# A change to a kernel

A Trainium2 kernel in Tile for eight cores. Each change is traced through the code before it is run; then its result is given, and at the end why.

## The inputs

From the reference program:

~~~python
kernel_name = 'mk_seq_postln_d1_jaxref_r4_8d1ddb'
~~~

The reference program's inputs, by name, type and shape, before any split over the cores:

~~~text
L0_attn_x: bfloat16 [4, 1024, 512]
L0_attn_Wq: bfloat16 [512, 1024]
L0_attn_Wk: bfloat16 [512, 256]
L0_attn_Wv: bfloat16 [512, 256]
L0_attn_Wo: bfloat16 [1024, 512]
L0_attn_lambda_q1: bfloat16 [32]
L0_attn_lambda_k1: bfloat16 [32]
L0_attn_lambda_q2: bfloat16 [32]
L0_attn_lambda_k2: bfloat16 [32]
L0_attn_gn_w: bfloat16 [1024]
L0_attn_gn_b: bfloat16 [1024]
L0_ffn_W_up: bfloat16 [2048, 512]
L0_ffn_W_gate: bfloat16 [2048, 512]
L0_ffn_W_down: bfloat16 [512, 2048]
~~~

## The kernel

This version passes the check below. Lines that stand in the diff are not repeated here, as marked.

~~~python
# ... lines 1 to 16 stand in the diff
    return {
        "L0_attn_Wq": (None, j),
        "L0_attn_Wk": (None, j),
        "L0_attn_Wv": (None, j),
        "L0_attn_gn_w": (j,),
        "L0_attn_gn_b": (j,),
        "L0_ffn_W_up": (r, None),
        "L0_ffn_W_gate": (r, None),
        "L0_ffn_W_down": (None, r),
    }
def _tables():
# ... lines 28 to 41 stand in the diff
    out = outs[0]
    cossin_np, rotid_np, blk_np = _tables()
    cs_d = nc.inline_tensor(cossin_np, name="cs_tab")
    ri_d = nc.inline_tensor(rotid_np, name="ri_tab")
    bo_d = nc.inline_tensor(blk_np, name="bo_tab")
    with (
        tc.tile_pool(name="const", bufs=1) as cp,
        tc.tile_pool(name="big", bufs=5) as bp,
# ... lines 50 to 166 stand in the diff
            nc.vector.tensor_scalar(out=sc[:], in0=pw[:, 0:3], scalar1=1e-8, scalar2=None, op0=ALU.add)
            th = cp.tile([128, 2, 3], F32, name="wth")
            nc.vector.tensor_scalar(out=th[:, 0, :], in0=sc[:], scalar1=0.5, scalar2=None, op0=ALU.mult)
            nc.vector.tensor_scalar(out=th[:, 1, :], in0=sc[:], scalar1=-0.5, scalar2=None, op0=ALU.mult)
# ... lines 171 to 253 stand in the diff
            pg = psM.tile([128, 512], F32, tag="m", name=f"pg{b}")
            nc.tensor.matmul(pg[:, 0:4], lhsT=bones[:], rhs=mv[:].rearrange("p a b -> p (a b)"), start=True, stop=True)
            gs = cp.tile([128, 2, 2], F32, name=f"gs{b}")
            nc.vector.tensor_copy(out=gs[:].rearrange("p a b -> p (a b)"), in_=pg[:, 0:4])
            gv = cp.tile([128, 2], F32, name=f"gv{b}")
            nc.vector.tensor_tensor(out=gv[:], in0=gs[:, :, 0], in1=gs[:, :, 0], op=ALU.mult)
            nc.vector.tensor_tensor(out=gv[:], in0=gs[:, :, 1], in1=gv[:], op=ALU.subtract)
            nc.vector.tensor_scalar(out=gv[:], in0=gv[:], scalar1=1e-5, scalar2=None, op0=ALU.add)
            nc.gpsimd.tensor_tensor(out=gv[:], in0=gv[:], in1=neghalf[:], op=ALU.pow)
            ga = cp.tile([128, 2], F32, name=f"ga{b}")
            nc.vector.tensor_tensor(out=ga[:], in0=gv[:], in1=gn08[:, 0, :], op=ALU.mult)
# ... lines 265 to 271 stand in the diff
                    in0=OT[:, blk, :].rearrange("p (r t) -> p r t", r=8),
# ... lines 273 to 283 stand in the diff
            mv = wp.tile([128, 2], F32, tag="lnmv", name=f"lnmv{nm}")
            nc.vector.bn_aggr(out=mv[:], in_=st[:])
            rs = wp.tile([128, 1], F32, tag="lnrs", name=f"lnrs{nm}")
# ... lines 287 to 339 stand in the diff
~~~

## The check

Each version is built for the chip and then run in the instruction-level simulator with its race detector on. The run must end, and the outputs must be finite and agree with the reference within bounds. A version can fail by a data race, a semaphore race, a deadlock, NaN or inf, wrong values, a read of memory that it has not written, or a refusal by the build. The simulator fills memory that was never written with NaN and refuses most reads of bytes that still belong to an earlier tile. Tile gives a tile its slot at its first write; tiles of one tag take their slots in the order in which the code first writes them, while other ready work may be reordered; a deadlock over slots is found when the kernel is built.

## Change 1, to the kernel above

~~~diff
--- before.py
+++ after.py
@@ -1,16 +1,21 @@
 import math
+import ml_dtypes
 import numpy as np
 import concourse.bass as bass
 import concourse.tile as tile
 from concourse import mybir
 BF = mybir.dt.bfloat16
 F32 = mybir.dt.float32
+I32 = mybir.dt.int32
 ACT = mybir.ActivationFunctionType
 ALU = mybir.AluOpType
 AX = mybir.AxisListType
+ENG = mybir.EngineType
 GROUP = [list(range(8))]
 T = 1024
 SCALE = 1.0 / math.sqrt(32.0)
+RL_LO = 1e-30
+RL_HI = 1e20
 def input_shard_spec():
     j = ("core_b", "hbm")
     r = ("core_a", "core_b", "hbm")
@@ -28,14 +33,15 @@
     d = np.arange(128) % 32
     inv = 1.0 / 10000.0 ** ((d // 2) * 2 / 32.0)
     ang = inv[:, None] * np.arange(T)[None, :]
-    cossin = np.concatenate([np.cos(ang), np.sin(ang)], axis=1).astype(np.float32)
+    cossin = np.concatenate([np.cos(ang), np.sin(ang)], axis=1)
     rot = np.zeros((128, 128), np.float32)
     for p in range(0, 128, 2):
         rot[p + 1, p] = -1.0
         rot[p, p + 1] = 1.0
     ident = np.eye(128, dtype=np.float32)
     blk = np.kron(np.eye(2), np.ones((64, 64))).astype(np.float32) / 64.0
-    return cossin, np.concatenate([rot, ident], axis=1), blk
+    bf = ml_dtypes.bfloat16
+    return cossin.astype(bf), np.concatenate([rot, ident], axis=1).astype(bf), blk
 def kernel(tc, ins, outs):
     nc = tc.nc
     x = ins["L0_attn_x"]
@@ -50,117 +56,153 @@
         tc.tile_pool(name="work", bufs=2) as wp,
         tc.tile_pool(name="psS", bufs=3, space=bass.MemoryType.PSUM) as psS,
         tc.tile_pool(name="psM", bufs=2, space=bass.MemoryType.PSUM) as psM,
+        tc.manual_schedule(engines={ENG.PE, ENG.Activation, ENG.Pool}),
     ):
         pid = nc.sync.partition_id()
-        xt = []
-        for b in range(2):
-            xb = bp.tile([128, 8, 512], BF, tag="big", name=f"x{b}")
-            xt.append(xb)
+        rotid = cp.tile([128, 256], BF, name="rotid")
+        nc.scalar.dma_start(out=rotid[:], in_=ri_d[:, :])
+        rot = rotid[:, 0:128]
+        ident = rotid[:, 128:256]
+        xt = [bp.tile([128, 8, 512], BF, tag="big", name="x0"), None]
         def load_x(b):
             src = x[bass.ds((pid // 4) * 2 + b, 1), :, :].rearrange("o (n p) d -> p (o n) d", p=128)
             for h in range(4):
                 nc.sync.dma_start(out=xt[b][:, 2 * h : 2 * h + 2, :], in_=src[:, 2 * h : 2 * h + 2, :])
-        load_x(0)
-        rotid = cp.tile([128, 256], BF, name="rotid")
-        nc.gpsimd.dma_start(out=rotid[:], in_=ri_d[:, :])
-        rot = rotid[:, 0:128]
-        ident = rotid[:, 128:256]
+        wk1 = cp.tile([128, 4, 64], BF, name="wk1")
+        nc.scalar.dma_start(out=wk1[:], in_=ins["L0_attn_Wk"][:, :].rearrange("(k p) f -> p k f", p=128))
         wq = cp.tile([128, 4, 256], BF, name="wq")
         nc.scalar.dma_start(out=wq[:], in_=ins["L0_attn_Wq"][:, :].rearrange("(k p) f -> p k f", p=128))
-        wk = cp.tile([128, 4, 2, 64], BF, name="wk")
-        for c in range(2):
-            nc.scalar.dma_start(out=wk[:, :, c, :], in_=ins["L0_attn_Wk"][:, :].rearrange("(k p) f -> p k f", p=128))
+        load_x(0)
+        cs = cp.tile([128, 2, T], BF, name="cs")
+        for h in range(2):
+            nc.sync.dma_start(out=cs[:, :, h * 512 : (h + 1) * 512], in_=cs_d[:, :].rearrange("p (c t) -> p c t", c=2)[:, :, h * 512 : (h + 1) * 512])
         wv = cp.tile([128, 4, 64], BF, name="wv")
-        nc.scalar.dma_start(out=wv[:], in_=ins["L0_attn_Wv"][:, :].rearrange("(k p) f -> p k f", p=128))
-        cs = cp.tile([128, 2 * T], BF, name="cs")
-        nc.gpsimd.dma_start(out=cs[:], in_=cs_d[:, :])
-        bones = cp.tile([128, 128], F32, name="bones")
-        nc.sync.dma_start(out=bones[:], in_=bo_d[:, :])
+        nc.sync.dma_start(out=wv[:], in_=ins["L0_attn_Wv"][:, :].rearrange("(k p) f -> p k f", p=128))
         wnat = bp.tile([128, 4, 1024], BF, tag="big", name="wnat")
         wu_n = wnat[:, 0, :].rearrange("p (n d) -> p n d", n=2)
         wg_n = wnat[:, 1, :].rearrange("p (n d) -> p n d", n=2)
         wd_n = wnat[:, 2, :].rearrange("p (n d) -> p n d", n=4)
-        nc.scalar.dma_start(out=wu_n, in_=ins["L0_ffn_W_up"][:, :].rearrange("(n p) d -> p n d", p=128))
-        nc.scalar.dma_start(out=wg_n, in_=ins["L0_ffn_W_gate"][:, :].rearrange("(n p) d -> p n d", p=128))
-        nc.scalar.dma_start(out=wd_n, in_=ins["L0_ffn_W_down"][:, :].rearrange("(n p) e -> p n e", p=128))
+        nc.sync.dma_start(out=wu_n, in_=ins["L0_ffn_W_up"][:, :].rearrange("(n p) d -> p n d", p=128))
+        nc.sync.dma_start(out=wg_n, in_=ins["L0_ffn_W_gate"][:, :].rearrange("(n p) d -> p n d", p=128))
+        nc.sync.dma_start(out=wd_n, in_=ins["L0_ffn_W_down"][:, :].rearrange("(n p) e -> p n e", p=128))
         lam4 = cp.tile([128, 4, 32], BF, name="lam4")
         for n, k in enumerate(("q1", "k1", "q2", "k2")):
             nc.sync.dma_start(out=lam4[:, n, :], in_=ins["L0_attn_lambda_" + k][None, :].to_broadcast([128, 32]))
+        xt[1] = bp.tile([128, 8, 512], BF, tag="big", name="x1")
+        load_x(1)
         gnwb = cp.tile([128, 2, 2], BF, name="gnwb")
         nc.sync.dma_start(out=gnwb[:, 0, :], in_=ins["L0_attn_gn_w"][:].rearrange("(b p) -> p b", p=128))
         nc.sync.dma_start(out=gnwb[:, 1, :], in_=ins["L0_attn_gn_b"][:].rearrange("(b p) -> p b", p=128))
-        load_x(1)
+        bones = cp.tile([128, 128], F32, name="bones")
+        nc.sync.dma_start(out=bones[:], in_=bo_d[:, :])
         wo = cp.tile([128, 8, 512], BF, name="wo")
-        nc.scalar.dma_start(out=wo[:], in_=ins["L0_attn_Wo"][:, :].rearrange("(k p) d -> p k d", p=128))
+        nc.sync.dma_start(out=wo[:], in_=ins["L0_attn_Wo"][:, :].rearrange("(k p) d -> p k d", p=128))
         xres = cp.tile([128, 4, 512], BF, name="xres")
         nc.sync.dma_start(out=xres[:], in_=x[:, bass.ds(pid * 128, 128), :].rearrange("b p d -> p b d"))
+        warm = cp.tile([128, 512], BF, name="warm")
+        nc.vector.memset(warm[:], 0.0)
         neghalf = cp.tile([128, 2], F32, name="neghalf")
         nc.gpsimd.memset(neghalf[:], -0.5)
-        lprod = cp.tile([128, 2, 32], F32, name="lprod")
-        nc.vector.tensor_tensor(out=lprod[:], in0=lam4[:, 0:4:2, :], in1=lam4[:, 1:4:2, :], op=ALU.mult)
-        lsum = cp.tile([128, 2], F32, name="lsum")
-        nc.vector.tensor_reduce(out=lsum[:], in_=lprod[:], axis=AX.X, op=ALU.add)
-        lexp = cp.tile([128, 2], F32, name="lexp")
-        nc.scalar.activation(out=lexp[:], in_=lsum[:], func=ACT.Exp)
-        nlam = cp.tile([128, 1], F32, name="nlam")
-        nc.vector.tensor_tensor(out=nlam[:], in0=lexp[:, 1:2], in1=lexp[:, 0:1], op=ALU.subtract)
-        nc.vector.tensor_scalar(out=nlam[:], in0=nlam[:], scalar1=-0.2, scalar2=None, op0=ALU.add)
-        gn08 = cp.tile([128, 2, 2], F32, name="gn08")
-        nc.vector.tensor_scalar(out=gn08[:], in0=gnwb[:], scalar1=0.8, scalar2=None, op0=ALU.mult)
-        qk = {}
-        vaug = {}
-        def project(b, evac_act):
+        onesf = cp.tile([128, 128], F32, name="onesf")
+        nc.gpsimd.memset(onesf[:], 1.0 / (2048 * 512))
+        one1 = cp.tile([128, 1], F32, name="one1")
+        nc.gpsimd.memset(one1[:], 1.0)
+        vaug = []
+        for b in range(2):
+            va = cp.tile([128, 8, 65], BF, name=f"va{b}")
+            nc.gpsimd.memset(va[:, :, 64:65], 1.0)
+            vaug.append(va)
+        wk = cp.tile([128, 4, 2, 64], BF, name="wk")
+        for c in range(2):
+            nc.vector.tensor_copy(out=wk[:, :, c, :], in_=wk1[:])
+        pwarm = psS.tile([128, 2, 512], F32, tag="S", name="pwarm")
+        for n in range(10):
+            nc.tensor.matmul(pwarm[:, n % 2, :], lhsT=warm[:, 0:128], rhs=warm[:], start=True, stop=True)
+        qk = [cp.tile([128, 3, T], BF, name=f"qr{b}") for b in range(2)]
+        def project_units(b, dense):
             xT = bp.tile([128, 4, T], BF, tag="big", name=f"xT{b}")
-            for n in range(8):
+            qr, va = qk[b], vaug[b]
+            state = {}
+            def xpose(n):
                 pt = psM.tile([128, 4, 128], BF, tag="m", name=f"pt{b}_{n}")
                 for k in range(4):
                     nc.tensor.transpose(pt[:, k, :], xt[b][:, n, k * 128 : (k + 1) * 128], ident)
-                if evac_act and n % 2:
+                if dense and n % 2:
                     nc.scalar.copy(out=xT[:, :, n * 128 : (n + 1) * 128], in_=pt[:])
                 else:
                     nc.vector.tensor_copy(out=xT[:, :, n * 128 : (n + 1) * 128], in_=pt[:])
-            va = cp.tile([128, 8, 65], BF, name=f"va{b}")
-            nc.gpsimd.memset(va[:, :, 64:65], 1.0)
-            qr = cp.tile([128, 3, T], BF, name=f"qr{b}")
-            for h in range(2):
-                ts = slice(h * 512, (h + 1) * 512)
-                for blk in (2, 0, 1):
+            def proj(h, blk):
+                if dense:
                     pp = psS.tile([128, 2, 512], F32, tag="S", name=f"pp{b}{h}{blk}")
+                    dst, rdst = pp[:, 0, :], pp[:, 1, :]
+                else:
+                    pp = psM.tile([128, 512], F32, tag="m", name=f"pp{b}{h}{blk}")
+                    dst, rdst = pp[:], None
+                for k in range(4):
+                    w = wk[:, k, :, :] if blk == 2 else wq[:, k, blk * 128 : (blk + 1) * 128]
+                    nc.tensor.matmul(dst, lhsT=w, rhs=xT[:, k, h * 512 : (h + 1) * 512], start=(k == 0), stop=(k == 3))
+                qs = wp.tile([128, 512], BF, tag="qs", bufs=3, name=f"qs{b}{h}{blk}")
+                if dense:
+                    nc.scalar.copy(out=qs[:], in_=dst)
+                else:
+                    nc.vector.tensor_copy(out=qs[:], in_=dst)
+                t1 = wp.tile([128, 512], BF, tag="t1", name=f"t1{b}{h}{blk}")
+                eng = nc.vector if dense else nc.gpsimd
+                eng.tensor_tensor(out=t1[:], in0=qs[:], in1=cs[:, 0, h * 512 : h * 512 + 512], op=ALU.mult)
+                state[h, blk] = (qs, t1, rdst)
+            def rope(h, blk):
+                qs, t1, pr = state.pop((h, blk))
+                if pr is None:
+                    prt = psM.tile([128, 512], F32, tag="m", name=f"pr{b}{h}{blk}")
+                    pr = prt[:]
+                nc.tensor.matmul(pr, lhsT=rot, rhs=qs[:], start=True, stop=True)
+                t2 = wp.tile([128, 512], BF, tag="t2", name=f"t2{b}{h}{blk}")
+                nc.vector.tensor_tensor(out=t2[:], in0=pr, in1=cs[:, 1, h * 512 : h * 512 + 512], op=ALU.mult)
+                nc.vector.tensor_tensor(out=qr[:, blk, h * 512 : (h + 1) * 512], in0=t1[:], in1=t2[:], op=ALU.add)
+            def vproj(half):
+                if half == 0:
+                    state["pv"] = psM.tile([128, 8, 64], F32, tag="m", name=f"pv{b}")
+                pv = state["pv"]
+                for n in range(4 * half, 4 * half + 4):
                     for k in range(4):
-                        w = wk[:, k, :, :] if blk == 2 else wq[:, k, blk * 128 : (blk + 1) * 128]
-                        nc.tensor.matmul(pp[:, 0, :], lhsT=w, rhs=xT[:, k, ts], start=(k == 0), stop=(k == 3))
-                    qs = wp.tile([128, 512], BF, tag="qs", name=f"qs{b}{h}{blk}")
-                    if evac_act:
-                        nc.scalar.copy(out=qs[:], in_=pp[:, 0, :])
-                    else:
-                        nc.vector.tensor_copy(out=qs[:], in_=pp[:, 0, :])
-                    nc.tensor.matmul(pp[:, 1, :], lhsT=rot, rhs=qs[:], start=True, stop=True)
-                    t1 = wp.tile([128, 512], BF, tag="t1", name=f"t1{b}{h}{blk}")
-                    nc.vector.tensor_tensor(out=t1[:], in0=qs[:], in1=cs[:, h * 512 : h * 512 + 512], op=ALU.mult)
-                    t2 = wp.tile([128, 512], BF, tag="t2", name=f"t2{b}{h}{blk}")
-                    nc.vector.tensor_tensor(out=t2[:], in0=pp[:, 1, :], in1=cs[:, T + h * 512 : T + h * 512 + 512], op=ALU.mult)
-                    nc.vector.tensor_tensor(out=qr[:, blk, ts], in0=t1[:], in1=t2[:], op=ALU.add)
-                if h == 0:
-                    pv = psM.tile([128, 8, 64], F32, tag="m", name=f"pv{b}")
-                    for n in range(8):
-                        for k in range(4):
-                            nc.tensor.matmul(pv[:, n, :], lhsT=xT[:, k, n * 128 : (n + 1) * 128], rhs=wv[:, k, :], start=(k == 0), stop=(k == 3), skip_group_check=True)
+                        nc.tensor.matmul(pv[:, n, :], lhsT=xT[:, k, n * 128 : (n + 1) * 128], rhs=wv[:, k, :], start=(n == 0 and k == 0), stop=(k == 3), skip_group_check=True)
+                if half == 1:
                     nc.vector.tensor_copy(out=va[:, :, 0:64], in_=pv[:])
-            qk[b] = qr
-            vaug[b] = va
-        def ternary():
+            def vboth():
+                vproj(0)
+                vproj(1)
+            order = [lambda n=n: xpose(n) for n in range(4)]
+            seq = [(h, blk) for h in range(2) for blk in (2, 0, 1)]
+            for n, (h, blk) in enumerate(seq):
+                if n == 1:
+                    order += [lambda n=n: xpose(n) for n in range(4, 8)] if not dense else []
+                order.append(lambda h=h, blk=blk: proj(h, blk))
+                if n >= 1:
+                    order.append(lambda p=seq[n - 1]: rope(*p))
+                if dense and n < 3:
+                    for m in ((4, 5), (6,), (7,))[n]:
+                        order.append(lambda m=m: xpose(m))
+                if n == 3:
+                    order.append(vboth)
+            order.append(lambda p=seq[-1]: rope(*p))
+            return order
+        W = {}
+        def ternary_abs():
             part = cp.tile([128, 3], F32, name="wpart")
             for n in range(3):
                 nc.scalar.activation(out=wnat[:, 3, :], in_=wnat[:, n, :], func=ACT.Abs, accum_out=part[:, n : n + 1])
+            W["part"] = part
+        def ternary_gather():
             allp = cp.tile([128, 8, 3], F32, name="allp")
             with tc.collective(replica_groups=GROUP, shared_outs=[allp[:]], sems=1) as cc:
                 (s0,) = cc.sems
-                inc = cc.remote_dma_broadcast_einops(allp[:], part[:], remote_sem=s0, repeat="R p f -> S p R f")
-                cc.wait_inc(s0, inc, acquire=[allp[:]])
+                inc = cc.remote_dma_broadcast_einops(allp[:], W["part"][:], remote_sem=s0, repeat="R p f -> S p R f")
+                W["pend"] = lambda: cc.wait_inc(s0, inc, acquire=[allp[:]])
+                W["pend"]()
+            W["allp"] = allp
+        def ternary_scale():
             tot = cp.tile([128, 3], F32, name="wtot")
-            nc.vector.tensor_reduce(out=tot[:], in_=allp[:].rearrange("p r f -> p f r"), axis=AX.X, op=ALU.add)
-            onesf = cp.tile([128, 128], F32, name="onesf")
-            nc.gpsimd.memset(onesf[:], 1.0 / (2048 * 512))
+            nc.vector.tensor_reduce(out=tot[:], in_=W["allp"][:].rearrange("p r f -> p f r"), axis=AX.X, op=ALU.add)
             pw = psM.tile([128, 512], F32, tag="m", name="pw")
             nc.tensor.matmul(pw[:, 0:3], lhsT=onesf[:], rhs=tot[:], start=True, stop=True)
             sc = cp.tile([128, 3], F32, name="wsc")
@@ -171,83 +213,154 @@
             ssum = cp.tile([128, 1], F32, name="ssum")
             nc.vector.tensor_tensor(out=ssum[:], in0=sc[:, 1:2], in1=sc[:, 2:3], op=ALU.mult)
             nc.vector.tensor_tensor(out=ssum[:], in0=ssum[:], in1=th[:, 0, 0:1], op=ALU.mult)
-            wsend = bp.tile([128, 3072], BF, tag="big", name="wsend")
-            for n in range(3):
-                w = wnat[:, n, :]
-                a = wp.tile([128, 1024], BF, tag="wa", bufs=1, name=f"wa{n}")
-                c = wp.tile([128, 1024], BF, tag="wc", bufs=1, name=f"wc{n}")
-                tq = wp.tile([128, 1024], BF, tag="wt", bufs=1, name=f"wt{n}")
-                nc.vector.tensor_scalar(out=a[:], in0=w, scalar1=th[:, 0, n : n + 1], scalar2=None, op0=ALU.is_gt)
-                nc.vector.tensor_scalar(out=c[:], in0=w, scalar1=th[:, 1, n : n + 1], scalar2=None, op0=ALU.is_lt)
-                nc.vector.tensor_tensor(out=tq[:], in0=a[:], in1=c[:], op=ALU.subtract)
-                na, nb = (2, 4) if n < 2 else (4, 2)
-                ws = wsend[:, n * 1024 : (n + 1) * 1024].rearrange("p (k a c) -> p k a c", k=nb, a=na)
-                for i in range(na):
-                    pt = psM.tile([128, 4, 128], BF, tag="m", name=f"wtp{n}{i}")
-                    for k in range(nb):
-                        nc.tensor.transpose(pt[:, k, :], tq[:, i * nb * 128 + k * 128 : i * nb * 128 + (k + 1) * 128], ident)
-                    nc.vector.tensor_copy(out=ws[:, :, i, :], in_=pt[:, 0:nb, :])
+            W["th"], W["ssum"] = th, ssum
+            W["wsend"] = bp.tile([128, 3072], BF, tag="big", name="wsend")
+        def ternary_quant(n):
+            w, c, th = wnat[:, n, :], wnat[:, 3, :], W["th"]
+            nc.vector.tensor_scalar(out=c, in0=w, scalar1=th[:, 1, n : n + 1], scalar2=None, op0=ALU.is_lt)
+            nc.vector.scalar_tensor_tensor(out=w, in0=w, scalar=th[:, 0, n : n + 1], in1=c, op0=ALU.is_gt, op1=ALU.subtract)
+        def ternary_pose(n, half):
+            tq = wnat[:, n, :]
+            na, nb = (2, 4) if n < 2 else (4, 2)
+            ws = W["wsend"][:, n * 1024 : (n + 1) * 1024].rearrange("p (k a c) -> p a k c", k=nb, a=na)
+            ni = na // 2
+            pt = psM.tile([128, ni, nb, 128], BF, tag="m", name=f"wtp{n}{half}")
+            for i in range(ni):
+                for k in range(nb):
+                    s = ((half * ni + i) * nb + k) * 128
+                    nc.tensor.transpose(pt[:, i, k, :], tq[:, s : s + 128], ident)
+            nc.vector.tensor_copy(out=ws[:, half * ni : (half + 1) * ni, :, :], in_=pt[:])
+        def ternary_send():
             wall = cp.tile([128, 8, 3072], BF, name="wall")
             with tc.collective(replica_groups=GROUP, shared_outs=[wall[:]], sems=1) as cc:
                 (s0,) = cc.sems
-                inc = cc.remote_dma_broadcast_einops(wall[:], wsend[:], remote_sem=s0, repeat="R p f -> S p R f")
+                inc = cc.remote_dma_broadcast_einops(wall[:], W["wsend"][:], remote_sem=s0, repeat="R p f -> S p R f")
                 cc.wait_inc(s0, inc, acquire=[wall[:]])
-            return wall, th, ssum
-        def attention(b):
+            W["wall"] = wall
+        OTs = [bp.tile([128, 2, T], BF, tag="OT", bufs=2, name=f"OT{b}") for b in range(2)]
+        bst = [cp.tile([128, 2, 2, 6], F32, name=f"bst{b}") for b in range(2)]
+        rls = [cp.tile([128, 16, 4], F32, name=f"rl{b}") for b in range(2)]
+        Os = {}
+        steps = []
+        for b in range(2):
+            for i in range(8):
+                for blk in range(2):
+                    for j0 in range(0, i + 1, 4):
+                        steps.append((b, i, blk, j0, min(4, i + 1 - j0)))
+        NS = len(steps)
+        Stile, etile, accs = {}, {}, {}
+        def scores(u):
+            b, i, blk, j0, n = steps[u]
+            qr = qk[b]
+            S = [psS.tile([128, 2, 512], F32, tag="S", name=f"S{u}_{p}") for p in range(2)]
+            for jj in range(n):
+                j = j0 + jj
+                for rg in range(4):
+                    ps = slice(rg * 32, rg * 32 + 32)
+                    nc.tensor.matmul(
+                        S[rg // 2][:, rg % 2, jj * 128 : (jj + 1) * 128],
+                        lhsT=qr[ps, 2, j * 128 : (j + 1) * 128],
+                        rhs=qr[ps, blk, i * 128 : (i + 1) * 128],
+                        start=True, stop=True, skip_group_check=True,
+                    )
+            Stile[u] = S
+        def exps(u, p):
+            b, i, blk, j0, n = steps[u]
+            e = wp.tile([128, 2, 512], BF, tag="e", bufs=6, name=f"e{u}_{p}")
+            nc.scalar.activation(out=e[:, :, 0 : n * 128], in_=Stile[u][p][:, :, 0 : n * 128], func=ACT.Exp, scale=SCALE)
+            if j0 + n == i + 1:
+                dg = e[:, :, (n - 1) * 128 : n * 128]
+                nc.gpsimd.affine_select(out=dg, in_=dg, pattern=[[0, 2], [1, 128]], compare_op=ALU.is_ge, fill=0.0, base=0, channel_multiplier=-1)
+            etile[u, p] = e
+        def av(u, p):
+            b, i, blk, j0, n = steps[u]
+            if j0 == 0 and p == 0:
+                accs[b, i, blk] = psM.tile([128, 4, 65], F32, tag="m", name=f"acc{b}{i}{blk}")
+            acc = accs[b, i, blk]
+            e = etile.pop((u, p))
+            for jj in range(n):
+                for m in range(2):
+                    nc.tensor.matmul(
+                        acc[:, 2 * p + m, :],
+                        lhsT=e[:, m, jj * 128 : (jj + 1) * 128],
+                        rhs=vaug[b][:, j0 + jj, :],
+                        start=(j0 == 0 and jj == 0 and p == 0 and m == 0),
+                        stop=(j0 + jj == i),
+                        skip_group_check=True,
+                    )
+            if p == 1 and j0 + n == i + 1:
+                finish_block(b, i, blk, acc, "")
+        def finish_block(b, i, blk, acc, sfx):
+            if blk == 0:
+                Os[b, i] = wp.tile([128, 2, 128], BF, tag="O" + sfx, bufs=1 if sfx else 3, name=f"O{b}{i}{sfx}")
+            O = Os[b, i]
+            rl = rls[b][:, 2 * i + blk, :]
+            nc.vector.reciprocal(out=rl, in_=acc[:, :, 64])
+            nrm = wp.tile([128, 2, 2, 64], F32, tag="nrm" + sfx, bufs=1 if sfx else 2, name=f"nrm{b}{i}{blk}{sfx}")
+            nc.vector.tensor_tensor(out=nrm[:].rearrange("p a m f -> p (a m) f"), in0=acc[:, :, 0:64], in1=rl[:, :, None].to_broadcast([128, 4, 64]), op=ALU.mult)
+            nc.vector.scalar_tensor_tensor(
+                out=O[:, blk, :].rearrange("p (a f) -> p a f", a=2),
+                in0=nrm[:, :, 1, :], scalar=nlam[:, 0:1], in1=nrm[:, :, 0, :], op0=ALU.mult, op1=ALU.add,
+            )
+        def transpose_O(b, i, sfx=""):
+            O, OT = Os.pop((b, i)), OTs[b]
+            po = psM.tile([128, 2, 128], BF, tag="m", name=f"po{b}{i}{sfx}")
+            for blk in range(2):
+                nc.tensor.transpose(po[:, blk, :], O[:, blk, :], ident)
+            nc.vector.tensor_copy(out=OT[:, :, i * 128 : (i + 1) * 128], in_=po[:])
+            if i % 4 == 3:
+                for blk in range(2):
+                    nc.vector.bn_stats(out=bst[b][:, blk, i // 4, :], in_=OT[:, blk, (i - 3) * 128 : (i + 1) * 128])
+        def guard(b):
+            ext = cp.tile([128, 2], F32, name=f"ext{b}")
+            flat = rls[b][:].rearrange("p a m -> p (a m)")
+            nc.vector.tensor_reduce(out=ext[:, 0:1], in_=flat, axis=AX.X, op=ALU.min)
+            nc.vector.tensor_reduce(out=ext[:, 1:2], in_=flat, axis=AX.X, op=ALU.max)
+            nc.vector.tensor_scalar(out=ext[:, 0:1], in0=ext[:, 0:1], scalar1=RL_LO, scalar2=None, op0=ALU.is_lt)
+            bad = cp.tile([128, 1], F32, name=f"bad{b}")
+            nc.vector.scalar_tensor_tensor(out=bad[:], in0=ext[:, 1:2], scalar=RL_HI, in1=ext[:, 0:1], op0=ALU.is_gt, op1=ALU.add)
+            pb = psM.tile([1, 1], F32, tag="m", name=f"pb{b}")
+            nc.tensor.matmul(pb[:], lhsT=bad[:], rhs=one1[:], start=True, stop=True)
+            flag = cp.tile([1, 1], I32, name=f"flag{b}")
+            nc.vector.tensor_copy(out=flag[:], in_=pb[:])
+            rv = nc.values_load(flag[0:1, 0:1], min_val=0, max_val=128)
+            with tc.If(rv > 0):
+                exact_attention(b)
+        def exact_attention(b):
             qr, va = qk[b], vaug[b]
-            OT = bp.tile([128, 2, T], BF, tag="OT", bufs=1, name=f"OT{b}")
-            bst = cp.tile([128, 2, 2, 6], F32, name=f"bst{b}")
+            sx = bp.tile([128, 1024], F32, tag="big", name=f"xs{b}")
+            xe = bp.tile([128, 2, 1024], BF, tag="big", name=f"xe{b}")
+            mx = wp.tile([128, 1], F32, tag="xm", bufs=1, name=f"xm{b}")
             for i in range(8):
-                O = wp.tile([128, 2, 128], BF, tag="O", name=f"O{b}{i}")
+                L = (i + 1) * 128
                 for blk in range(2):
-                    acc = psM.tile([128, 4, 65], F32, tag="m", name=f"acc{b}{i}{blk}")
-                    for j0 in range(0, i + 1, 4):
-                        n = min(4, i + 1 - j0)
-                        S = [psS.tile([128, 2, 512], F32, tag="S", name=f"S{b}{i}{blk}{j0}{p}") for p in range(2)]
-                        for jj in range(n):
-                            j = j0 + jj
-                            for rg in range(4):
-                                ps = slice(rg * 32, rg * 32 + 32)
-                                nc.tensor.matmul(
-                                    S[rg // 2][:, rg % 2, jj * 128 : (jj + 1) * 128],
-                                    lhsT=qr[ps, 2, j * 128 : (j + 1) * 128],
-                                    rhs=qr[ps, blk, i * 128 : (i + 1) * 128],
-                                    start=True, stop=True, skip_group_check=True,
-                                )
-                        for p in range(2):
-                            e = wp.tile([128, 2, 512], BF, tag="e", bufs=6, name=f"e{b}{i}{blk}{j0}{p}")
-                            nc.scalar.activation(out=e[:, :, 0 : n * 128], in_=S[p][:, :, 0 : n * 128], func=ACT.Exp, scale=SCALE)
-                            if j0 + n == i + 1:
-                                dg = e[:, :, (n - 1) * 128 : n * 128]
-                                nc.gpsimd.affine_select(out=dg, in_=dg, pattern=[[0, 2], [1, 128]], compare_op=ALU.is_ge, fill=0.0, base=0, channel_multiplier=-1)
-                            for jj in range(n):
-                                for m in range(2):
-                                    nc.tensor.matmul(
-                                        acc[:, 2 * p + m, :],
-                                        lhsT=e[:, m, jj * 128 : (jj + 1) * 128],
-                                        rhs=va[:, j0 + jj, :],
-                                        start=(j0 == 0 and jj == 0 and p == 0 and m == 0),
-                                        stop=(j0 + jj == i),
-                                        skip_group_check=True,
-                                    )
-                    rl = wp.tile([128, 4, 1], F32, tag="rl", name=f"rl{b}{i}{blk}")
-                    nc.vector.reciprocal(out=rl[:], in_=acc[:, :, 64:65])
-                    nrm = wp.tile([128, 2, 2, 64], F32, tag="nrm", name=f"nrm{b}{i}{blk}")
-                    nc.vector.tensor_tensor(out=nrm[:].rearrange("p a m f -> p (a m) f"), in0=acc[:, :, 0:64], in1=rl[:].to_broadcast([128, 4, 64]), op=ALU.mult)
-                    nc.vector.scalar_tensor_tensor(
-                        out=O[:, blk, :].rearrange("p (a f) -> p a f", a=2),
-                        in0=nrm[:, :, 1, :], scalar=nlam[:, 0:1], in1=nrm[:, :, 0, :], op0=ALU.mult, op1=ALU.add,
-                    )
-                po = psM.tile([128, 2, 128], BF, tag="m", name=f"po{b}{i}")
-                for blk in range(2):
-                    nc.tensor.transpose(po[:, blk, :], O[:, blk, :], ident)
-                nc.vector.tensor_copy(out=OT[:, :, i * 128 : (i + 1) * 128], in_=po[:])
-                if i % 4 == 3:
-                    for blk in range(2):
-                        nc.vector.bn_stats(out=bst[:, blk, i // 4, :], in_=OT[:, blk, (i - 3) * 128 : (i + 1) * 128])
+                    acc = psM.tile([128, 4, 65], F32, tag="m", name=f"xacc{b}{i}{blk}")
+                    for rg in range(4):
+                        ps = slice(rg * 32, rg * 32 + 32)
+                        nm = f"{b}{i}{blk}{rg}"
+                        for s0 in range(0, L, 512):
+                            s1 = min(L, s0 + 512)
+                            Sx = psM.tile([128, 512], F32, tag="m", name=f"xS{nm}{s0}")
+                            nc.tensor.matmul(Sx[:, 0 : s1 - s0], lhsT=qr[ps, blk, i * 128 : (i + 1) * 128], rhs=qr[ps, 2, s0:s1], start=True, stop=True)
+                            nc.vector.tensor_copy(out=sx[:, s0:s1], in_=Sx[:, 0 : s1 - s0])
+                        dg = sx[:, L - 128 : L]
+                        nc.gpsimd.affine_select(out=dg, in_=dg, pattern=[[-1, 128]], compare_op=ALU.is_ge, fill=-3.0e38, base=0, channel_multiplier=1)
+                        nc.vector.tensor_reduce(out=mx[:], in_=sx[:, 0:L], axis=AX.X, op=ALU.max)
+                        nc.vector.tensor_scalar(out=sx[:, 0:L], in0=sx[:, 0:L], scalar1=mx[:, 0:1], scalar2=None, op0=ALU.subtract)
+                        nc.scalar.activation(out=xe[:, 0, 0:L], in_=sx[:, 0:L], func=ACT.Exp, scale=SCALE)
+                        pt = psM.tile([128, 8, 128], BF, tag="m", name=f"xp{nm}")
+                        for j in range(i + 1):
+                            nc.tensor.transpose(pt[:, j, :], xe[:, 0, j * 128 : (j + 1) * 128], ident)
+                        nc.vector.tensor_copy(out=xe[:, 1, 0:L], in_=pt[:, 0 : i + 1, :].rearrange("p a b -> p (a b)"))
+                        for j in range(i + 1):
+                            nc.tensor.matmul(acc[:, rg, :], lhsT=xe[:, 1, j * 128 : (j + 1) * 128], rhs=va[:, j, :], start=(rg == 0 and j == 0), stop=(j == i), skip_group_check=True)
+                    finish_block(b, i, blk, acc, "x")
+                transpose_O(b, i, "x")
+        def group_norm_send(b):
+            OT = OTs[b]
             mv = cp.tile([128, 2, 2], F32, name=f"mv{b}")
             for blk in range(2):
-                nc.vector.bn_aggr(out=mv[:, blk, :], in_=bst[:, blk, :, :].rearrange("p a b -> p (a b)"))
+                nc.vector.bn_aggr(out=mv[:, blk, :], in_=bst[b][:, blk, :, :].rearrange("p a b -> p (a b)"))
             sq = cp.tile([128, 2, 1], F32, name=f"sq{b}")
             nc.vector.tensor_tensor(out=sq[:], in0=mv[:, :, 0:1], in1=mv[:, :, 0:1], op=ALU.mult)
             nc.vector.tensor_tensor(out=mv[:, :, 1:2], in0=mv[:, :, 1:2], in1=sq[:], op=ALU.add)
@@ -265,7 +378,7 @@
             gc = cp.tile([128, 2], F32, name=f"gc{b}")
             nc.vector.tensor_tensor(out=gc[:], in0=gs[:, :, 0], in1=ga[:], op=ALU.mult)
             nc.vector.tensor_tensor(out=gc[:], in0=gn08[:, 1, :], in1=gc[:], op=ALU.subtract)
-            snd = bp.tile([128, 8, 256], BF, tag="snd", bufs=1, name=f"snd{b}")
+            snd = bp.tile([128, 8, 256], BF, tag="snd", bufs=2, name=f"snd{b}")
             for blk in range(2):
                 nc.vector.tensor_scalar(
                     out=snd[:, :, blk * 128 : (blk + 1) * 128],
@@ -273,11 +386,16 @@
                     scalar1=ga[:, blk : blk + 1], scalar2=gc[:, blk : blk + 1], op0=ALU.mult, op1=ALU.add,
                 )
             rcv = cp.tile([128, 8, 256], BF, name=f"rcv{b}")
-            with tc.collective(replica_groups=GROUP, shared_outs=[rcv[:]], sems=1) as cc:
-                (s0,) = cc.sems
-                inc = cc.remote_dma_broadcast_einops(rcv[:], snd[:], remote_sem=s0, rearrange="R p S f -> S p R f")
+            col = tc.collective(replica_groups=GROUP, shared_outs=[rcv[:]], sems=1)
+            cc = col.__enter__()
+            (s0,) = cc.sems
+            inc = cc.remote_dma_broadcast_einops(rcv[:], snd[:], remote_sem=s0, rearrange="R p S f -> S p R f")
+            rcvs[b] = rcv
+            def arrive():
                 cc.wait_inc(s0, inc, acquire=[rcv[:]])
-            return rcv
+                col.__exit__(None, None, None)
+            return arrive
+        rcvs = {}
         def layernorm(u, o, nm):
             st = wp.tile([128, 6], F32, tag="lnst", name=f"lnst{nm}")
             nc.vector.bn_stats(out=st[:], in_=u)
@@ -287,53 +405,162 @@
             nc.vector.tensor_scalar(out=rs[:], in0=mv[:, 1:2], scalar1=1e-5, scalar2=None, op0=ALU.add)
             nc.gpsimd.tensor_tensor(out=rs[:], in0=rs[:], in1=neghalf[:, 0:1], op=ALU.pow)
             nc.vector.tensor_scalar(out=o, in0=u, scalar1=mv[:, 0:1], scalar2=rs[:, 0:1], op0=ALU.subtract, op1=ALU.mult)
-        def ffn(b, rcv):
-            x1 = cp.tile([128, 2, 512], BF, name=f"x1{b}")
-            x1T = cp.tile([128, 4, 256], BF, name=f"x1T{b}")
-            for g in range(2):
-                py = psM.tile([128, 512], F32, tag="m", name=f"py{b}{g}")
-                for k in range(8):
+        class Ffn:
+            def __init__(self, b):
+                self.b = b
+                self.x1 = cp.tile([128, 2, 512], BF, name=f"x1{b}")
+                self.x1T = cp.tile([128, 4, 256], BF, name=f"x1T{b}")
+                self.hid = None
+                self.y2 = cp.tile([128, 2, 512], BF, name=f"y2{b}")
+                self.oall = {}
+            def wo_half(self, g, half):
+                b, rcv = self.b, rcvs[self.b]
+                if half == 0:
+                    self.py = psM.tile([128, 512], F32, tag="m", name=f"py{b}{g}")
+                for k in range(4 * half, 4 * half + 4):
                     s, blk = g * 4 + k // 2, k % 2
-                    nc.tensor.matmul(py[:], lhsT=rcv[:, s, blk * 128 : (blk + 1) * 128], rhs=wo[:, k, :], start=(k == 0), stop=(k == 7))
-                u = wp.tile([128, 512], F32, tag="u", name=f"u{b}{g}")
-                nc.vector.tensor_tensor(out=u[:], in0=py[:], in1=xres[:, 2 * g + b, :], op=ALU.add)
-                layernorm(u[:], x1[:, g, :], f"a{b}{g}")
+                    nc.tensor.matmul(self.py[:], lhsT=rcv[:, s, blk * 128 : (blk + 1) * 128], rhs=wo[:, k, :], start=(k == 0), stop=(k == 7))
+                if half == 1:
+                    u = wp.tile([128, 512], F32, tag="u", name=f"u{b}{g}")
+                    nc.vector.tensor_tensor(out=u[:], in0=self.py[:], in1=xres[:, 2 * g + b, :], op=ALU.add)
+                    layernorm(u[:], self.x1[:, g, :], f"a{b}{g}")
+            def pose(self, g):
+                b = self.b
                 pt = psM.tile([128, 4, 128], BF, tag="m", name=f"px{b}{g}")
                 for k in range(4):
-                    nc.tensor.transpose(pt[:, k, :], x1[:, g, k * 128 : (k + 1) * 128], ident)
-                nc.vector.tensor_copy(out=x1T[:, :, g * 128 : (g + 1) * 128], in_=pt[:])
-            hid = bp.tile([128, 16, 256], BF, tag="big", name=f"hid{b}")
-            for r in range(8):
-                pu = psS.tile([128, 2, 512], F32, tag="S", name=f"pu{b}{r}")
+                    nc.tensor.transpose(pt[:, k, :], self.x1[:, g, k * 128 : (k + 1) * 128], ident)
+                nc.vector.tensor_copy(out=self.x1T[:, :, g * 128 : (g + 1) * 128], in_=pt[:])
+            def expert(self, r, eb, dense):
+                b, wall, th_ = self.b, W["wall"], W["th"]
+                if self.hid is None:
+                    self.hid = bp.tile([128, 16, 256], BF, tag="big", name=f"hid{b}")
+                nb = 2 if dense else 1
+                N = nb * 256
+                if dense:
+                    pu = psS.tile([128, 2, 512], F32, tag="S", name=f"pu{b}{r}")
+                else:
+                    pu = psM.tile([128, 2, 256], F32, tag="m", name=f"pu{b}{r}{eb}")
                 for w in range(2):
-                    for eb in range(2):
+                    for q in range(nb):
                         for k in range(4):
-                            o = w * 1024 + k * 256 + eb * 128
-                            nc.tensor.matmul(pu[:, w, eb * 256 : (eb + 1) * 256], lhsT=wall[:, r, o : o + 128], rhs=x1T[:, k, :], start=(k == 0), stop=(k == 3), skip_group_check=True)
-                th = wp.tile([128, 512], F32, tag="th", name=f"th{b}{r}")
-                nc.scalar.activation(out=th[:], in_=pu[:, 0, :], func=ACT.Tanh, scale=wth[:, 0, 0:1])
-                ug = wp.tile([128, 512], F32, tag="ug", name=f"ug{b}{r}")
-                nc.vector.scalar_tensor_tensor(out=ug[:], in0=th[:], scalar=1.0, in1=pu[:, 0, :], op0=ALU.add, op1=ALU.mult)
-                nc.vector.tensor_tensor(out=hid[:, 2 * r : 2 * r + 2, :].rearrange("p a t -> p (a t)"), in0=ug[:], in1=pu[:, 1, :], op=ALU.mult)
-            y2 = cp.tile([128, 2, 512], BF, name=f"y2{b}")
-            for g in range(2):
-                pd = psM.tile([128, 512], F32, tag="m", name=f"pd{b}{g}")
-                for k in range(16):
-                    nc.tensor.matmul(pd[:], lhsT=hid[:, k, g * 128 : (g + 1) * 128], rhs=wall[:, k // 2, 2048 + (k % 2) * 512 : 2048 + (k % 2) * 512 + 512], start=(k == 0), stop=(k == 15))
-                z = wp.tile([128, 512], F32, tag="u", name=f"z{b}{g}")
-                nc.vector.scalar_tensor_tensor(out=z[:], in0=pd[:], scalar=ssum[:, 0:1], in1=x1[:, g, :], op0=ALU.mult, op1=ALU.add)
-                layernorm(z[:], y2[:, g, :], f"b{b}{g}")
-            oall = bp.tile([128, 8, 1024], BF, tag="oall", bufs=1, name=f"oall{b}")
-            with tc.collective(replica_groups=GROUP, shared_outs=[oall[:]], sems=1) as cc:
+                            o = w * 1024 + k * 256 + (eb + q) * 128
+                            nc.tensor.matmul(
+                                pu[:, w, q * 256 : (q + 1) * 256], lhsT=wall[:, r, o : o + 128], rhs=self.x1T[:, k, :],
+                                start=(k == 0 and (dense or w == 0) and (q == 0)), stop=(k == 3), skip_group_check=True,
+                            )
+                th = wp.tile([128, 512], F32, tag="th", name=f"th{b}{r}{eb}")
+                nc.scalar.activation(out=th[:, 0:N], in_=pu[:, 0, :], func=ACT.Tanh, scale=th_[:, 0, 0:1])
+                ug = wp.tile([128, 512], F32, tag="ug", name=f"ug{b}{r}{eb}")
+                nc.vector.scalar_tensor_tensor(out=ug[:, 0:N], in0=th[:, 0:N], scalar=1.0, in1=pu[:, 0, :], op0=ALU.add, op1=ALU.mult)
+                nc.vector.tensor_tensor(out=self.hid[:, 2 * r + eb : 2 * r + eb + nb, :].rearrange("p a t -> p (a t)"), in0=ug[:, 0:N], in1=pu[:, 1, :], op=ALU.mult)
+            def down(self, g, quarter):
+                b, wall = self.b, W["wall"]
+                if quarter == 0:
+                    self.pd = psM.tile([128, 512], F32, tag="m", name=f"pd{b}{g}")
+                for k in range(4 * quarter, 4 * quarter + 4):
+                    nc.tensor.matmul(self.pd[:], lhsT=self.hid[:, k, g * 128 : (g + 1) * 128], rhs=wall[:, k // 2, 2048 + (k % 2) * 512 : 2048 + (k % 2) * 512 + 512], start=(k == 0), stop=(k == 15))
+                if quarter == 3:
+                    z = wp.tile([128, 512], F32, tag="u", name=f"z{b}{g}")
+                    nc.vector.scalar_tensor_tensor(out=z[:], in0=self.pd[:], scalar=W["ssum"][:, 0:1], in1=self.x1[:, g, :], op0=ALU.mult, op1=ALU.add)
+                    layernorm(z[:], self.y2[:, g, :], f"b{b}{g}")
+            def gather_out(self, g):
+                oall = bp.tile([128, 8, 512], BF, tag="big", name=f"oall{self.b}{g}")
+                col = tc.collective(replica_groups=GROUP, shared_outs=[oall[:]], sems=1)
+                cc = col.__enter__()
                 (s0,) = cc.sems
-                inc = cc.remote_dma_broadcast_einops(oall[:], y2[:].rearrange("p a b -> p (a b)"), remote_sem=s0, repeat="R p f -> S p R f")
-                cc.wait_inc(s0, inc, acquire=[oall[:]])
-            for g in range(2):
-                nc.sync.dma_start(out=out[2 * g + b, :, :].rearrange("(r p) d -> p r d", p=128), in_=oall[:, :, g * 512 : (g + 1) * 512])
-        project(0, True)
-        wall, wth, ssum = ternary()
-        rcv0 = attention(0)
-        project(1, False)
-        rcv1 = attention(1)
-        ffn(0, rcv0)
-        ffn(1, rcv1)
+                inc = cc.remote_dma_broadcast_einops(oall[:], self.y2[:, g, :], remote_sem=s0, repeat="R p f -> S p R f")
+                def store():
+                    cc.wait_inc(s0, inc, acquire=[oall[:]])
+                    col.__exit__(None, None, None)
+                    nc.sync.dma_start(out=out[2 * g + self.b, :, :].rearrange("(r p) d -> p r d", p=128), in_=oall[:])
+                return store
+        p0 = project_units(0, True)
+        for f in p0:
+            f()
+        lprod = cp.tile([128, 2, 32], F32, name="lprod")
+        nc.vector.tensor_tensor(out=lprod[:], in0=lam4[:, 0:4:2, :], in1=lam4[:, 1:4:2, :], op=ALU.mult)
+        lsum = cp.tile([128, 2], F32, name="lsum")
+        nc.vector.tensor_reduce(out=lsum[:], in_=lprod[:], axis=AX.X, op=ALU.add)
+        lexp = cp.tile([128, 2], F32, name="lexp")
+        nc.scalar.activation(out=lexp[:], in_=lsum[:], func=ACT.Exp)
+        nlam = cp.tile([128, 1], F32, name="nlam")
+        nc.vector.tensor_tensor(out=nlam[:], in0=lexp[:, 1:2], in1=lexp[:, 0:1], op=ALU.subtract)
+        nc.vector.tensor_scalar(out=nlam[:], in0=nlam[:], scalar1=-0.2, scalar2=None, op0=ALU.add)
+        gn08 = cp.tile([128, 2, 2], F32, name="gn08")
+        nc.vector.tensor_scalar(out=gn08[:], in0=gnwb[:], scalar1=0.8, scalar2=None, op0=ALU.mult)
+        ternary_abs()
+        ffn0, ffn1 = Ffn(0), Ffn(1)
+        fill = []
+        scores(0)
+        pending = {}
+        for u in range(NS):
+            b, i, blk, j0, n = steps[u]
+            exps(u, 0)
+            exps(u, 1)
+            if u == 1:
+                ternary_gather()
+                p1 = project_units(1, False)
+                fill += p1[:4]
+                fill += [ternary_scale]
+                rest = [lambda n=n, h=h: ternary_pose(n, h) for n in range(3) for h in range(2)]
+                quant = [lambda n=n: ternary_quant(n) for n in range(3)]
+                mid = []
+                for q in range(3):
+                    mid += [quant[q], rest[2 * q], rest[2 * q + 1]]
+                mid.append(ternary_send)
+                body = p1[4:]
+                while body or mid:
+                    if body:
+                        fill.append(body.pop(0))
+                    if mid:
+                        fill.append(mid.pop(0))
+            if u + 1 < NS:
+                scores(u + 1)
+            if u > 0:
+                av(u - 1, 1)
+                pb, pi, pblk, pj0, pn = steps[u - 1]
+                if pblk == 1 and pj0 + pn == pi + 1:
+                    fill.insert(0, lambda pb=pb, pi=pi: transpose_O(pb, pi))
+            if u == 27:
+                guard(0)
+                pending[0] = group_norm_send(0)
+            if u == 30:
+                pending.pop(0)()
+                for g in range(2):
+                    fill += [lambda g=g, h=h: ffn0.wo_half(g, h) for h in range(2)]
+                fill += [lambda: ffn0.pose(0), lambda: ffn0.pose(1)]
+                fill += [lambda r=r, e=e: ffn0.expert(r, e, False) for r in range(8) for e in range(2)]
+            left = 24 - u if u < 24 else 1
+            take = max(1, -(-len(fill) // max(1, left))) if u < 24 else 1
+            for _ in range(take):
+                if fill:
+                    fill.pop(0)()
+            av(u, 0)
+        av(NS - 1, 1)
+        transpose_O(1, 7)
+        for f in fill[:2]:
+            f()
+        fill = fill[2:]
+        guard(1)
+        arrive1 = group_norm_send(1)
+        for f in fill:
+            f()
+        for g in range(2):
+            for q in range(4):
+                ffn0.down(g, q)
+        arrive1()
+        for g in range(2):
+            for h in range(2):
+                ffn1.wo_half(g, h)
+        st00 = ffn0.gather_out(0)
+        st00()
+        st01 = ffn0.gather_out(1)
+        st01()
+        ffn1.pose(0)
+        ffn1.pose(1)
+        for r in range(8):
+            ffn1.expert(r, 0, True)
+        for g in range(2):
+            for q in range(4):
+                ffn1.down(g, q)
+            ffn1.gather_out(g)()
~~~

### Trace

1. Hunks in order.
   - Imports, `I32`, `ENG`, `RL_LO`/`RL_HI`. `_tables` returns bf16 for `cossin` and `rot|ident`.
   - `tc.manual_schedule` for PE, Activation and Pool. Loads move to the sync and scalar queues. `wk1` feeds a DVE-built `wk`; `warm`, `onesf`, `one1` and early `vaug` are new.
   - `project` becomes `project_units`, a list of closures with dense (psS) and sparse (psM) forms.
   - Ternary is split into abs, gather, scale, quant, pose and send; quantisation is in place in `wnat`.
   - Attention becomes `scores`/`exps`/`av` over `steps`; `finish_block`, `transpose_O`, `guard` and `exact_attention` are new.
   - `snd` and `OT` get 2 bufs; `rcv` collectives are entered and exited by hand.
   - `Ffn` class, `oall` in tag `big`; a driver with the `fill` list.

2. Loads. `rotid` and `cs` are BF tiles loaded on scalar/sync, and DMA casts belong to GpSimd only. Does any cast remain there? `return cossin.astype(bf), ....astype(bf), blk` makes both sources bf16, and `bones` is F32 from F32. `cs_d` is [128, 2048], viewed as c=2, t=1024, and `cs[:, 1, ...]` is the sine half. Every other load keeps its source and dtype. `wk` is written by two DVE copies from `wk1` before `proj`. Closed.

3. SBUF in bytes per partition. `big` 5×8192 = 40960, `OT` 8192, `snd` 8192: 57344. `const`: `wall` 49152, `qr` 12288, `wo` 8192, `rcv` 8192, `x1`+`x1T`+`y2` 12288, `xres` and `cs` 4096 each, and the rest about 11 KB: about 109344. `work`: `e` 12288, `u`, `th`, `ug` 4096 each, `qs` 3072, `t1`, `t2`, `nrm` 2048 each, `O` 1536, the x-suffixed tiles about 1.6 KB, the rest small: about 37100. The total is about 203800, or 199 KiB, under the roughly 208 KiB usable that the Trainium skill's SBUF page gives. PSUM: 3×2 + 2×1 = 8 banks, exactly full.

4. Projection order. Dense: `xpose` 0–3, `proj(0,2)`, 4, 5, `proj(0,0)`, `rope(0,2)`, 6, `proj(0,1)`, `rope(0,0)`, 7, then `proj(1,2)`. h=1 reads columns 512–1023, written by 4–7, all earlier. Sparse: 4–7 are put in at n==1, before the h=1 projections. `t1` has 2 bufs: `proj(n)` precedes `rope(n-1)`, so two are live, and the third waits on an already emitted rope. `qs` has 3. Dense `pp` tiles: two live of three. No cycle.

5. Accumulation flags. `pv` starts only at n==0, k==0; that clears the written bits of the whole bank (Trainium skill, PSUM page), so the other column groups overwrite first and then add. Sparse `pu` is one bank with start only at w=0, k=0; dense `pu` starts once in each of its two banks, at q=0. `acc` starts once, at p=0, m=0, jj=0, j0=0, and `av(u,0)` always precedes `av(u,1)`. `scores` puts each row group in its own bank within a step. Sound.

6. Step counts. i=0..3 give 2 steps each and i=4..7 give 4 each: 24 per batch, `NS` = 48. `scores(24)` is emitted at u=23, before that trip's fill. Has `qk[1]` been written? Step 24 is (1,0,0,0,1), reading blocks 2 and 0, columns 0–127, from `rope(0,2)` and `rope(0,0)`. At u=1 `fill` holds 4+1+27 = 32 units and `take` is 2; both ropes sit in the first half, and the two or so units left at u=23 are the tail (`rope(1,1)` and near it). `vboth` also precedes `av(24,0)`. At u=23 `left` is 1, so everything drains before u=24. Closed by `take = max(1, -(-len(fill) // max(1, left)))`.

7. psM slots (2) under fixed PE order. `acc` can be open through a fill, so a fill unit must need only one slot at a time. `proj`, `rope`, `xpose`, `pose` and sparse `expert` each hold one. `wo_half` holds `py` across units. u=30 takes `transpose_O(1,2)`. u=31: `av(30,1)` closes its acc, `py` opens, `av(31,0)` opens acc: two. u=32: `av(31,1)` closes acc, `transpose_O(1,3)` uses that slot, then acc for step 32 follows. u=33: `wo_half(0,1)` closes `py`. u=34 and u=35 repeat for g=1. A transpose is inserted only just after an acc closes and before the next opens, so three are never needed.

8. psS and `e`. At u, `exps(u,0)` and `exps(u,1)` are issued before `scores(u+1)`; its first tile takes the third slot and its second waits for `exps(u,0)`, which depends only on earlier PE work. `e` has 6 slots and at most about three live. ACT's order (`lexp`, abs, exps) has no wait on a later PE instruction.

9. `big` order: x0, wnat, x1, xT0, xT1 fill five. `wsend` waits for x0, read last by the emitted dense transposes. Inside the If at u=27, `xs0` and `xe0` need two slots: xT0, x1 and wnat are finished by then. `hid0` follows; at `guard(1)` only `hid0` is live. `oall` tiles come after, with `hid1` at most beside them. No shortage.

10. Ternary. `ternary_abs` reads rows 0–2 and writes scratch row 3; `ternary_quant` writes row 3, then w in place as (w > th) − (w < −th), the old `a − c`. The `p a k c` view with s = ((half·ni+i)·nb+k)·128 lands where the old `ws[:, :, i, :]` did. n=2, half=1, i=1, k=1: s = 896, a=3, offset (1·4+3)·128 in the send layout, as before. `W["th"]`, `W["wall"]` and `W["ssum"]` are set before the first expert at u≥30.

11. Guard. `rls[0]` needs all 16 rows: `av(23,1)` at u=24 writes the last, and `transpose_O(0,7)` is taken in that same u, before u=27. At u=27 `av(26,1)` has closed its acc, so psM is empty for the If; the exact path holds acc plus one. `flag` is 0 for ordinary sums (reciprocals between 1e-30 and 1e20), so the branch is skipped and `OT`, `bst` stay. The [1,1] matmul reads `bad` and `one1`, both written; `flag` is a 4-byte DVE copy. How `values_load` is lowered is not visible.

12. Collectives. `rcv0` is entered after `guard(0)` and exited at u=30; none other opens between. `rcv1` is entered after `guard(1)` and exited before `gather_out`. Each wait follows its own send on every core. `rcvs[b]` is set before `wo_half` runs, and `rcvs = {}` precedes the driver. `gather_out` for `ffn0` follows both `down` loops, so `y2` is written.

13. Leftovers. u=30..47 take 18 units, 5 of them transposes, leaving 9 expert units; two run before `guard(1)`, seven after, all before `ffn0.down`. `transpose_O(1,7)` is called by hand, once. Engines: Pool gets only SBUF operands (`t1` from `qs` and `cs`, `affine_select`); PSUM reads stay on DVE and ACT, one PSUM tensor per DVE instruction. `t1`'s Pool read of `qs` is a tracked read.

14. Weighing. No fault follows from the printed lines. The riskiest accesses are `py` kept open across fill units beside `acc` in two psM slots, closed by transposes being inserted only when `pblk == 1 and pj0 + pn == pi + 1`, and `scores(24)` ahead of the last fill, closed by its need for h=0 only. What remains is builder behaviour around the If and the hand-entered collectives. The forecast is a pass.

Verdict before the run: it passes the check (chance of passing: 77 in 100).

### Result

The version passed the check.

## Why change 1 passed

A near version read memory that it had not written, or went out of bounds:

~~~text
concourse.bass_interp.WorkerFailure: Worker process crashed during simulation: 1 (exit code 1), 2 (exit code 1), 3 (exit code 1), 4 (exit code 1), 5 (exit code 1), 6 (exit code 1), 7 (exit code 1), 8 (exit code 1)
Worker 1 raised RuntimeError: Attempt to read data for sbuf tensor xT0_186 (id: 34) accessed memory that's partially uninitialized
(The other workers' errors are in this exception's `raised`, and on stderr.)
~~~

From that version to this one:

~~~diff
--- before.py
+++ after.py
@@ -180,11 +180,10 @@
                 if n >= 1:
                     order.append(lambda p=seq[n - 1]: rope(*p))
-                if dense and n < 4:
-                    order.append(lambda n=n: xpose(4 + n))
+                if dense and n < 3:
+                    for m in ((4, 5), (6,), (7,))[n]:
+                        order.append(lambda m=m: xpose(m))
                 if n == 3:
                     order.append(vboth)
             order.append(lambda p=seq[-1]: rope(*p))
-            if dense:
-                xp = [f for f in order]
             return order
         W = {}
~~~

Each `proj(h, blk)` reads a whole half of `xT`, `rhs=xT[:, k, h * 512 : (h + 1) * 512]`, while `xpose(n)` fills only 128 columns. The code's rule is that all four blocks of a half must be written in code order before the first `proj` of that half; a later write cannot serve an earlier read.

In the dense list this is tight. `seq[3]` is (1, 2), which needs blocks 4 to 7, columns 512 to 1023. `for m in ((4, 5), (6,), (7,))[n]` appends 4 and 5 after n=0, 6 after n=1 and 7 after n=2, so all precede that `proj`.

The near version had `if dense and n < 4` with `xpose(4 + n)`. Block 7 then came after n=3, behind `proj(1, 2)`, which read columns 896 to 1023 unwritten. Its message names the tile, `sbuf tensor xT0_186`, as "partially uninitialized". It does not name the instruction; this `proj` is the only reader of columns 896 to 1023 that the near list puts ahead of `xpose(7)`. The deleted `xp` list was never used in the lines shown.

The sparse list (batch 1) adds blocks 4 to 7 together at n==1, and both versions share it.

On a chip. No chip run of this version is shown, and a pass in the simulator leaves that open.

The trace in hindsight. The forecast was right. Step 4 decided it: it lists 4, 5, 6 and 7 ahead of `proj(1,2)`, the order the near version broke, though step 14 ranked other places as riskiest.

Step 1 calls `onesf` new, but the old `ternary` already had it, and the diff only moves it up. Step 6 is false twice. "both ropes sit in the first half": of the 32 units, `rope(0,2)` is 18th and `rope(0,0)` 22nd. "the two or so units left at u=23": replaying `take` with the seven inserted transposes leaves one, `rope(1,1)`. Its conclusion stands: when `scores(24)` is emitted at u=23 only that h=1 rope is left, and the list is empty before u=24.

Step 11 left the lowering of `values_load` open and step 14 the hand-entered collectives; the pass settles both for the build and this run. Whether the guarded branch works on extreme inputs is not run.

To carry over. When producer steps are interleaved with consumers in a list of closures, write out the order and check that every block of the slice a consumer reads has its writer earlier, above all at the first consumer of a new half.
